# A change to a kernel

A Trainium2 kernel in raw Bass. Each change is traced through the code before it is run; then its result is given, and at the end why.

## The inputs

From the reference program:

~~~python
kernel_name = 'mk_pixart_resid_d4_seqx_r8_9f5b7a'
~~~

The reference program's inputs, by name, type and shape:

~~~text
x: float32 [2, 512, 128]
cond_1024: float32 [2, 128]
ctx_1024: float32 [2, 77, 128]
mask_BxS_bf0: bool [2, 512]
mask_BxS2_bf0: bool [2, 77]
L0_xcond_q_mu: float32 [1, 1, 128]
L0_xcond_q_logsig: float32 [1, 1, 128]
L0_xcond_lnkv_g: float32 [128]
L0_xcond_lnkv_b: float32 [128]
L0_xcond_lnq_g: float32 [128]
L0_xcond_lnq_b: float32 [128]
L0_xcond_lnm_g: float32 [128]
L0_xcond_lnm_b: float32 [128]
L0_xcond_lnp_g: float32 [128]
L0_xcond_lnp_b: float32 [128]
L0_xcond_wk: float32 [128, 128]
L0_xcond_bk: float32 [128]
L0_xcond_wv: float32 [128, 128]
L0_xcond_bv: float32 [128]
L0_xcond_wq: float32 [128, 128]
L0_xcond_bq: float32 [128]
L0_xcond_wu: float32 [128, 128]
L0_xcond_bu: float32 [128]
L0_xcond_w1: float32 [128, 128]
L0_xcond_b1: float32 [128]
L0_xcond_w2: float32 [128, 128]
L0_xcond_b2: float32 [128]
L0_ffn_gate_w: float32 [8, 128]
L0_ffn_experts_gate_up: float32 [8, 352, 128]
L0_ffn_experts_down: float32 [8, 128, 176]
L0_ffn_shared_gate_w: float32 [352, 128]
L0_ffn_shared_up_w: float32 [352, 128]
L0_ffn_shared_down_w: float32 [128, 352]
L0_ffn_shared_expert_gate_w: float32 [1, 128]
L1_xcond_W_att: float32 [256, 128]
L1_xcond_V_att: float32 [128, 1]
L1_xcond_Wi: float32 [256, 384]
L1_xcond_Uh: float32 [128, 384]
L1_xcond_b: float32 [384]
L1_ffn_router_w: float32 [128, 16]
L1_ffn_expert_bias: float32 [16]
L1_ffn_shared_w1: float32 [1, 128, 512]
L1_ffn_shared_w2: float32 [1, 128, 512]
L1_ffn_shared_w3: float32 [1, 512, 128]
L1_ffn_routed_w1: float32 [16, 128, 128]
L1_ffn_routed_w2: float32 [16, 128, 128]
L1_ffn_routed_w3: float32 [16, 128, 128]
L2_xcond_attn1_wq: float32 [128, 1024]
L2_xcond_attn1_wk: float32 [128, 1024]
L2_xcond_attn1_wv: float32 [128, 1024]
L2_xcond_attn1_wo: float32 [1024, 128]
L2_xcond_attn1_bo: float32 [128]
L2_xcond_attn2_wq: float32 [128, 1024]
L2_xcond_attn2_wk: float32 [128, 1024]
L2_xcond_attn2_wv: float32 [128, 1024]
L2_xcond_attn2_wo: float32 [1024, 128]
L2_xcond_attn2_bo: float32 [128]
L2_xcond_ff_w1: float32 [128, 1024]
L2_xcond_ff_b1: float32 [1024]
L2_xcond_ff_w2: float32 [512, 128]
L2_xcond_ff_b2: float32 [128]
L2_xcond_norm1_w: float32 [128, 256]
L2_xcond_norm1_b: float32 [256]
L2_xcond_norm2_w: float32 [128, 256]
L2_xcond_norm2_b: float32 [256]
L2_xcond_norm3_w: float32 [128, 256]
L2_xcond_norm3_b: float32 [256]
L2_ffn_fast_b: float32 [16, 16]
L2_ffn_w_fc: float32 [512, 128]
L2_ffn_w_proj: float32 [128, 512]
L2_ffn_u: float32 [512, 16]
L2_ffn_v: float32 [16, 128]
L2_ffn_gate: float32 []
L3_xcond_n1_w: float32 [6, 256, 128]
L3_xcond_n1_b: float32 [6, 256]
L3_xcond_n2_w: float32 [6, 256, 128]
L3_xcond_n2_b: float32 [6, 256]
L3_xcond_n3_w: float32 [6, 256, 128]
L3_xcond_n3_b: float32 [6, 256]
L3_xcond_qkv_w: float32 [6, 384, 128]
L3_xcond_so_w: float32 [6, 128, 128]
L3_xcond_cq_w: float32 [6, 128, 128]
L3_xcond_ck_w: float32 [6, 128, 128]
L3_xcond_cv_w: float32 [6, 128, 128]
L3_xcond_co_w: float32 [6, 128, 128]
L3_xcond_f1_w: float32 [6, 512, 128]
L3_xcond_f1_b: float32 [6, 512]
L3_xcond_f2_w: float32 [6, 128, 512]
L3_xcond_f2_b: float32 [6, 128]
L3_ffn_g1: float32 [128]
L3_ffn_g2: float32 [128]
L3_ffn_Wq: float32 [128, 128]
L3_ffn_Wkc: float32 [32, 128]
L3_ffn_Wvc: float32 [32, 128]
L3_ffn_Wo: float32 [128, 128]
L3_ffn_Wr: float32 [8, 128]
L3_ffn_expert_bias: float32 [8]
L3_ffn_sW1: float32 [128, 128]
L3_ffn_sW2: float32 [128, 128]
L3_ffn_sW3: float32 [128, 128]
L3_ffn_eW1: float32 [8, 128, 128]
L3_ffn_eW2: float32 [8, 128, 128]
L3_ffn_eW3: float32 [8, 128, 128]
~~~

## The kernel

This version passes the check below. Parts that the changes do not touch are left out, as marked.

~~~python
import concourse.bass as bass
from concourse import mybir
from contextlib import ExitStack
import math
import numpy as np
F32 = mybir.dt.float32
BF16 = mybir.dt.bfloat16
U8 = mybir.dt.uint8
ALU = mybir.AluOpType
ACT = mybir.ActivationFunctionType
AX = mybir.AxisListType.X
AXY = mybir.AxisListType.XY
B, T, D, S = 2, 512, 128, 77
NT = B * T
P = 128
TT = T // P
NTT = NT // P
# ... lines 18 to 25 left out
class Steps:
    def __init__(self, k, stage, lanes, lead=0, **steps):
        self.sems, self.place, self.size, self.lead, self.lanes = {}, {}, {}, lead, lanes
        for engine, names in steps.items():
            names = names.split()
            self.size[engine] = len(names)
            for lane in range(lanes):
                self.sems[engine, lane] = k.semaphore(f"{stage}_{engine}_{lane}")
            for i, name in enumerate(names):
                assert name not in self.place, name
                self.place[name] = (engine, i)
    def sem(self, name, lane=0):
        return self.sems[self.place[name][0], lane], 1
    def at(self, name, lane=0, round=0):
        engine, i = self.place[name]
        return self.sems[engine, lane], round * self.size[engine] + (i + 1 + self.lead * self.size[engine])
    def prime(self, eng, engine):
        for lane in range(self.lanes):
            eng.sem_inc(self.sems[engine, lane], self.lead * self.size[engine])
class Core:
    def __init__(self, nc, ctx, dram, layout):
        def sb(name, shape, dt=F32):
            return ctx.enter_context(nc.sbuf_tensor(name, shape, dt))
# ... lines 49 to 52 left out
        self.cond = sb("condT", [P, B])
# ... lines 54 to 56 left out
        self.ident = sb("ident", [P, P])
# ... lines 58 to 62 left out
        self.ps = ctx.enter_context(nc.psum_tensor("ps", [P, 8, 512], F32))
        self.signals = []
    def semaphore(self, name):
        self.signals.append(self.nc.alloc_semaphore(name))
        return self.signals[-1]
# ... lines 68 to 73 left out
    def weights(self, ctx, pack):
        rows = self.layout[pack]
        whole = ctx.enter_context(self.nc.sbuf_tensor("w_" + pack, [P, sum(n for _, _, n in rows)], F32))
        parts, at = {}, 0
# ... lines 78 to 83 left out
def center_pe(k, pe, st, name, src, width, banks, ready, weights=None):
# ... lines 85 to 88 left out
def variance_pe(k, pe, st, name, width, banks, sq=None, rnd=0):
# ... lines 90 to 94 left out
def square_act(k, act, st, name, width, banks, sq=None, rnd=0, shift=0.0):
# ... lines 96 to 100 left out
def rstd_act(k, act, st, name, width, banks, rstd=None, rnd=0):
# ... lines 102 to 109 left out
def norm_dve(k, dve, st, name, dst, width, banks, rstd=None, rnd=0, shift=None):
# ... lines 111 to 120 left out
def ln_pe(k, pe, st, name, src, width, banks, lanes, ready, rnd=0):
# ... lines 122 to 129 left out
def ln_act(k, act, st, name, width, banks, lanes, rnd=0):
# ... lines 131 to 142 left out
def ln_dve(k, dve, st, name, src, dst, width, banks, lanes, rnd=0, affine=None):
# ... lines 144 to 156 left out
def setup_stage(k, packs):
    nc = k.nc
    with ExitStack() as ctx:
        made = k.semaphore("constants_made")
        landed = k.semaphore("inputs_landed")
        block = ctx.enter_context(nc.Block())
        @block.sync
        def _(sp):
            sp.dma_start(k.x[:], k.dram["x"]).then_inc(landed, 16)
            sp.dma_start(k.ctxT[:], k.dram["ctx"]).then_inc(landed, 16)
            sp.dma_start(k.cond[:], k.dram["cond"]).then_inc(landed, 16)
# ... lines 168 to 171 left out
        def _(pool):
            nc.gpsimd.memset(k.ident[:], 0.0).then_inc(made, 1)
            nc.gpsimd.memset(k.mean_w[:], 1.0 / D).then_inc(made, 1)
# ... lines 175 to 180 left out
            nc.gpsimd.tensor_tensor(k.center[:], k.ident[:], k.mean_w[:], ALU.subtract).then_inc(made, 1)
# ... lines 182 to 197 left out
def store_stage(k, out):
    nc = k.nc
    with ExitStack() as ctx:
        stored = k.semaphore("result_stored")
# ... lines 202 to 206 left out
def slots_stage(k, w):
    nc, ps = k.nc, k.ps
    ROUNDS = 3
    SCALE = math.sqrt(D)
    with ExitStack() as ctx:
        def sb(name, shape, dt=F32):
            return ctx.enter_context(nc.sbuf_tensor("s0_" + name, shape, dt))
# ... lines 214 to 217 left out
        identb, ones3 = sb("identb", [P, P], BF16), sb("ones3", [P, T], BF16)
# ... lines 219 to 221 left out
        top, ssum = sb("top", [P, B]), sb("ssum", [P, B])
# ... lines 223 to 226 left out
        pre = Steps(k, "s0pre", 2,
                    pe="x.cent c.cent x.var c.var key val wqk cc vw ct", act="x.sq c.sq x.ln x.rstd c.ln c.rstd",
                    dve="x.norm c.norm c.affine kT vT kraw kk cs hi rest mid3 rest2 lo vws slots crow xb")
        st = Steps(k, "s0", 2,
                   pe="q.cent q.var logit colsum upd m.cent m.var w1 w2 p.cent p.var",
                   act="q.sq q.ln q.rstd e cs.ln cs.inv m.sq m.ln m.rstd gelu p.sq p.ln p.rstd",
                   dve="q.norm top inv attn updn mid m.norm w2o p.norm slots")
        end = k.semaphore("s0_added")
        block = ctx.enter_context(nc.Block())
        @block.gpsimd
        def _(pool):
            nc.gpsimd.memset(ones3[:], 1.0).then_inc(*one.sem("ones3"))
            nc.gpsimd.tensor_copy(identb[:], k.ident[:]).then_inc(*one.sem("identb"))
            pool.wait_ge(*one.at("identb"))
        @block.tensor
        def _(pe):
# ... lines 243 to 255 left out
            for r in range(ROUNDS):
# ... lines 257 to 269 left out
                if r == 0:
# ... lines 271 to 274 left out
                    for c in range(B):
                        pe.wait_ge(*pre.at("cs", c))
                        M(ps[0:S, 2 + 4 * c, 0:D], vT[:, c], w["wu"], start=True, stop=True).then_inc(*pre.sem("vw", c))
                    pe.wait_ge(*one.at("identb"))
                    for c in range(B):
                        pe.wait_ge(*pre.at("vws", c))
                        M(ps[0:3, 2 + 4 * c, 0:S], c3[0:S, c], identb[0:S, 0:S], start=True, stop=True).then_inc(*pre.sem("ct", c))
# ... lines 282 to 303 left out
        def _(act):
            A = nc.scalar.activation
            nc.scalar.preload_act_table_set("natural_log_exp_and_others")
            A(sig[:], w["q_logsig"], ACT.Exp).then_inc(*one.sem("sig"))
# ... lines 308 to 312 left out
            for r in range(ROUNDS):
                square_act(k, act, st, "q", T, QB, rnd=r, shift=cb[:, min(r, 1):min(r, 1) + 1])
                rstd_act(k, act, st, "q", T, QB, rnd=r)
                for c in range(B):
                    act.wait_ge(*st.at("top", c, r))
                    A(e[0:S, c], ps[0:S, 2 + 4 * c], ACT.Exp, bias=top[0:S, c:c + 1], accum_out=ssum[0:S, c:c + 1])\
                        .then_inc(*st.sem("e", c))
                for c in range(B):
                    act.wait_ge(*st.at("colsum", c, r))
                    A(rsum[:, c], ps[:, 3 + 4 * c], ACT.Ln).then_inc(*st.sem("cs.ln", c))
                    act.wait_ge(*st.at("cs.ln", c, r))
                    A(rsum[:, c], rsum[:, c], ACT.Exp, scale=-1.0).then_inc(*st.sem("cs.inv", c))
# ... lines 325 to 327 left out
                for c in range(B):
                    act.wait_ge(*st.at("w1", c, r))
                    A(hid[:, c], ps[:, 1 + 4 * c], ACT.Gelu, bias=b1p[:, 0:1]).then_inc(*st.sem("gelu", c))
# ... lines 331 to 334 left out
        def _(dve):
# ... lines 336 to 346 left out
            V.tensor_tensor(base[:], k.cond[:], w["b2"].broadcast_to([P, B]), ALU.add).then_inc(*one.sem("base"))
# ... lines 348 to 366 left out
            for c in range(B):
                rest = cs[0:S, c:c + 1]
                dve.wait_ge(*pre.at("cs", c))
                V.tensor_copy(c3[0:S, c, 0:1], rest).then_inc(*pre.sem("hi", c))
                dve.wait_ge(*pre.at("hi", c))
                V.tensor_tensor(rest, rest, c3[0:S, c, 0:1], ALU.subtract).then_inc(*pre.sem("rest", c))
                dve.wait_ge(*pre.at("rest", c))
                V.tensor_copy(c3[0:S, c, 1:2], rest).then_inc(*pre.sem("mid3", c))
                dve.wait_ge(*pre.at("mid3", c))
                V.tensor_tensor(rest, rest, c3[0:S, c, 1:2], ALU.subtract).then_inc(*pre.sem("rest2", c))
                dve.wait_ge(*pre.at("rest2", c))
                V.tensor_copy(c3[0:S, c, 2:3], rest).then_inc(*pre.sem("lo", c))
            for c in range(B):
                dve.wait_ge(*pre.at("vw", c))
                dve.wait_ge(*pre.at("lo", c))
                V.tensor_copy(vw[0:S, c], ps[0:S, 2 + 4 * c, 0:D]).then_inc(*pre.sem("vws", c))
# ... lines 383 to 387 left out
            for r in range(ROUNDS):
                norm_dve(k, dve, st, "q", lambda c: y[:, c], T, QB, rnd=r, shift=cb[:, min(r, 1):min(r, 1) + 1])
                for c in range(B):
                    dve.wait_ge(*st.at("logit", c, r))
                    V.tensor_reduce(top[0:S, c:c + 1], ps[0:S, 2 + 4 * c], AX, ALU.max, negate=True).then_inc(*st.sem("top", c))
# ... lines 393 to 422 left out
def norm_stage(k, label, dst=None, gains=None, w=None, b=None):
    nc, ps = k.nc, k.ps
    dst = k.xn if dst is None else dst
    BANKS = ((0, 2), (4, 6))
    with ExitStack() as ctx:
        st = Steps(k, label, 2, pe=LNC_PE.format("x"), act=LN_ACT.format("x"), dve=LNC_DVE.format("x"))
# ... lines 429 to 445 left out
        def _(dve):
            norm_dve(k, dve, st, "x", lambda c: dst[:, c], T, BANKS)
            if n:
                dve.wait_ge(*ga.at("emb"))
                nc.vector.tensor_tensor(gains[:], ps[:, 1, 0:n * B].rearrange("p (j b) -> p j b", b=B),
                                        b.unsqueeze(2).broadcast_to([P, n, B]), ALU.add).then_inc(*ga.sem("bias"))
                dve.wait_ge(*ga.at("bias"))
# ... lines 453 to 457 left out
class Experts:
    def __init__(self, k, ctx, label, dram):
# ... lines 460 to 463 left out
        self.landed = [k.semaphore(f"{label}_experts_landed{i}") for i in range(len(self.parts))]
# ... lines 465 to 469 left out
def moe_stage(k, label, kind, E, I, n_shared, experts, w):
    nc, ps = k.nc, k.ps
    N = E + n_shared
# ... lines 473 to 475 left out
    with ExitStack() as ctx:
        def sb(name, shape, dt=F32):
            return ctx.enter_context(nc.sbuf_tensor(f"{label}_{name}", shape, dt))
        logit, sel, eq, pick1, pick2 = (sb(n, [P, NTT, E]) for n in ("logit", "sel", "eq", "pick1", "pick2"))
        gate, rest = sb("gate", [P, NTT, N]), sb("rest", [P, NTT, N])
# ... lines 481 to 486 left out
        identb = sb("identb", [P, P], BF16)
# ... lines 488 to 498 left out
        th = sb("th", [P, 3, T])
        h, bg = sb("h", [P, NR, T]), sb("bg", [P, 3, T])
        st = Steps(k, label, 1, pe=" ".join(f"g{u} u{u}" for u in range(NU)), act=" ".join(f"t{u}" for u in range(NU)))
# ... lines 502 to 505 left out
        filled = k.semaphore(f"{label}_filled")
        turned = k.semaphore(f"{label}_turned")
        rows_in = k.semaphore(f"{label}_rows_in")
        ended = k.semaphore(f"{label}_ended")
# ... lines 510 to 551 left out
        def _(act):
# ... lines 553 to 558 left out
            if kind == "sigmoid":
                act.wait_ge(*rt.at("logits"))
                nc.scalar.activation(logit[:], lg[:, :, 0:E], ACT.Tanh, scale=0.5).then_inc(*rt.sem("prob"))
# ... lines 562 to 564 left out
            if kind == "scores":
                nc.scalar.activation(sg[:], lg[:, :, E], ACT.Tanh, scale=0.5).then_inc(*rt.sem("shared_tanh"))
            for u in range(NU + LAG):
# ... lines 568 to 580 left out
                nc.scalar.activation(th[:, u % 3], ps[:, GB[u % 2]], ACT.Tanh, scale=0.5).then_inc(*st.sem(f"t{u}"))
# ... lines 582 to 584 left out
        def _(pool):
            G = nc.gpsimd
            G.tensor_copy(identb[:], k.ident[:]).then_inc(filled, 1)
            G.tensor_tensor(third[:], k.ident[0:NG, 0:N], k.ident[0:NG, N:2 * N], ALU.add).then_inc(filled, 1)
            pool.wait_ge(filled, 2)
            G.tensor_tensor(third[:], third[:], k.ident[0:NG, 2 * N:3 * N], ALU.add).then_inc(filled, 1)
# ... lines 591 to 593 left out
            if N * I < cuts * P:
                G.memset(take[:, N * I:], 0.0).then_inc(filled, 1)
# ... lines 596 to 598 left out
            for u in range(NU):
                pool.wait_ge(*ac.at(f"c{u}"))
                pool.wait_ge(*fr.at(f"p{u}"))
                G.tensor_tensor(h[:, u % NR], h[:, u % NR], bg[:, u % 3], ALU.mult).then_inc(*dn.sem(f"h{u}"))
        @block.vector
        def _(dve):
# ... lines 605 to 607 left out
            def wide(a):
                return a[:].unsqueeze(2).broadcast_to([P, NTT, E])
            def over_tokens(a):
                return a.unsqueeze(1).broadcast_to([P, NTT, E])
            def silu(u):
# ... lines 613 to 615 left out
                V.scalar_tensor_tensor(out=h[:, u % NR], in0=th[:, u % 3], scalar=1.0, in1=ps[:, GB[u % 2]], op0=ALU.add, op1=ALU.mult)\
# ... lines 617 to 629 left out
            def pick_best(name, top, pick):
                step(name + ".max", V.tensor_reduce(top[:], sel[:], AX, ALU.max))
                step(name + ".eq", V.tensor_tensor(eq[:], sel[:], wide(top), ALU.is_equal))
                step(name + ".rank", V.tensor_tensor(eq[:], eq[:], over_tokens(w["rank"]), ALU.mult))
                step(name + ".first", V.tensor_reduce(first[:], eq[:], AX, ALU.max))
                step(name + ".pick", V.tensor_tensor(pick[:], eq[:], wide(first), ALU.is_equal))
            if kind == "sigmoid":
                dve.wait_ge(*rt.at("prob"))
                step("score", V.tensor_scalar(logit[:], logit[:], 0.5, 0.5, ALU.mult, ALU.add))
                step("sel", V.tensor_tensor(sel[:], logit[:], over_tokens(w["bias"]), ALU.add))
            else:
                dve.wait_ge(*rt.at("logits"))
                if kind == "renorm":
                    step("lg", V.tensor_tensor(logit[:], lg[:, :, 0:E], over_tokens(w["bias"]), ALU.add))
                else:
                    step("lg", V.tensor_copy(logit[:], lg[:, :, 0:E]))
                step("max", V.tensor_reduce(top1[:], logit[:], AX, ALU.max))
                step("sub", V.tensor_tensor(logit[:], logit[:], wide(top1), ALU.subtract))
                dve.wait_ge(*rt.at("prob"))
                step("sum", V.tensor_reduce(tot[:], logit[:], AX, ALU.add))
                step("inv", V.reciprocal(tot[:], tot[:]))
                step("score", V.tensor_tensor(logit[:], logit[:], wide(tot), ALU.mult))
# ... lines 652 to 655 left out
            if kind == "renorm":
                step("gap", V.tensor_tensor(first[:], top2[:], top1[:], ALU.subtract))
# ... lines 658 to 662 left out
                step("g2", V.tensor_tensor(pick2[:], pick2[:], wide(top2), ALU.mult))
                step("gates", V.tensor_tensor(gate[:, :, 0:E], pick1[:], pick2[:], ALU.add))
            else:
                step("both", V.tensor_tensor(pick1[:], pick1[:], pick2[:], ALU.add))
                step("gates", V.tensor_tensor(gate[:, :, 0:E], pick1[:], logit[:], ALU.mult))
            if kind == "scores":
                dve.wait_ge(*rt.at("shared_tanh"))
                step("shared", V.tensor_scalar(gate[:, :, E:N], sg[:].unsqueeze(2).broadcast_to([P, NTT, n_shared]),
                                               0.5, 0.5, ALU.mult, ALU.add))
            else:
                step("shared", V.memset(gate[:, :, E:N], 1.0))
            step("p0", V.tensor_copy(parts[:, :, 0], gate[:]))
            step("r0", V.tensor_tensor(rest[:], gate[:], parts[:, :, 0], ALU.subtract))
            step("p1", V.tensor_copy(parts[:, :, 1], rest[:]))
            step("p2", V.tensor_tensor(parts[:, :, 2], rest[:], parts[:, :, 1], ALU.subtract))
            for u in range(taken[1], NU):
                silu(u)
                times_up(u)
            for c in range(B):
                dve.wait_ge(*down.at(f"y{NU - B + c}"))
                V.tensor_tensor(k.x[:, c], k.x[:, c], ps[:, YB[c]], ALU.add).then_inc(ended, 1)
            dve.wait_ge(ended, 2)
def gru_stage(k, w):
    nc, ps = k.nc, k.ps
# ... lines 687 to 721 stand in the diff
                for c in range(B):
                    nc.tensor.matmul(ps[:, 4 * c, 0:S], w["att_e"], k.ctxT[:, c], start=True, stop=True).then_inc(*pre.sem("encp", c))
                for g in range(3):
                    for c in range(B):
                        if g:
                            pe.wait_ge(*pre.at(f"c{g - 1}_s", c))
                        nc.tensor.matmul(ps[:, 4 * c + 1, 0:S], w["wic"][:, g * D:(g + 1) * D], k.ctxT[:, c],
                                         start=True, stop=True).then_inc(*pre.sem(f"c{g}", c))
                for g in range(3):
                    for c in range(B):
                        if g >= 2:
                            pe.wait_ge(*ev.at(("ax" if c else "gx") + str(g - 2)))
                        nc.tensor.matmul(ps[:, 4 * c + 2 + g % 2], w["wix"][:, g * D:(g + 1) * D], k.xn[:, c],
                                         start=True, stop=True).then_inc(*pre.sem(f"g{g}", c))
                pe.wait_ge(*pre.at("encp_s", 0))
                pe.wait_ge(*ev.at("identb"))
                for i in range(12):
                    nc.tensor.matmul(ps[:, 0], identb[:], warm[:], start=True, stop=True)
            @block.scalar
            def _(act):
# ... lines 742 to 758 stand in the diff
                for c in range(B):
                    dve.wait_ge(*pre.at("encp", c))
                    V.tensor_copy(encp[:, c], ps[:, 4 * c, 0:S]).then_inc(*pre.sem("encp_s", c))
                for g in range(3):
                    for c in range(B):
                        dve.wait_ge(*pre.at(f"c{g}", c))
# ... lines 765 to 826 stand in the diff
                def tanh(c, t):
# ... lines 828 to 833 stand in the diff
                def candidate(c, t):
                    act.wait_ge(*st.at("zr", c, t))
# ... lines 836 to 842 stand in the diff
                    if t:
                        candidate(1, t - 1)
                    exp(0, t)
                    tanh(1, t)
                    candidate(0, t)
                    exp(1, t)
                candidate(1, T - 1)
            @block.vector
            def _(dve):
                V = nc.vector
                def weigh(name, g, c):
                    V.scalar_tensor_tensor(out=used[:, c, g], in0=encg[:, g, c], scalar=1.0, in1=e[:, c], op0=ALU.mult, op1=ALU.mult,
                                           accum_out=mac[:, c, g:g + 1]).then_inc(*st.sem(name, c))
                def fma(name, c, out, a, scalar, b):
# ... lines 857 to 881 stand in the diff
                    top(0, t)
                    if t:
                        update(1, t - 1)
                    mix(0, t)
                    top(1, t)
# ... lines 887 to 920 stand in the diff
    PAIRS4 = H4 // 2
    with ExitStack() as ctx:
        def sb(name, shape, dt=F32):
            return ctx.enter_context(nc.sbuf_tensor(f"{label}_{name}", shape, dt))
        q, key = sb("q", [P, B, T]), sb("k", [P, B, T])
        v = sb("v", [P, B, TT, DK4])
        ncol, nb, row = sb("ncol", [P, B, TT, H4]), sb("nb", [P, B, TT, H4, DK4], BF16), sb("row", [P, B, T], BF16)
        identb, onesb = sb("identb", [P, P], BF16), sb("onesb", [P, P], BF16)
        ex = sb("ex", [P, TT, PAIRS4, 2, T])
        inv, o = sb("inv", [P, B, T]), sb("o", [P, B, T])
        added = sb("added", [P, B, PAIRS4, 2, T])
        SUMS, TOTALS = 6, 7
        order = [("a", 0, t) for t in range(TT)] + [("th", 0, 0)]
        for t in range(TT):
            order += [("b", 0, t), ("a", 1, t)] + ([("v", 0, t - 1)] if t else [])
        order += [("v", 0, TT - 1), ("th", 1, 0), ("tot", 0, 0), ("b", 1, 0), ("w", 0, 0)]
        for t in range(1, TT):
            order += [("b", 1, t), ("v", 1, t - 1)]
        order += [("v", 1, TT - 1), ("tot", 1, 0), ("w", 1, 0)]
        two = [(t, p) for t in range(TT) for p in range(PAIRS4)]
        names = " ".join
        pe_steps = names(names(f"{what}{c}.{t}.{p}" for p in range(PAIRS4)) if what in "ab" else f"{what}{c}.{t}" for what, c, t in order)
        st = Steps(k, label, 1, pe="q0 k0 v0 q1 k1 v1 " + pe_steps,
                   act="qc0 qc1 " + names(names(f"e{c}.{t}.{p}" for t, p in two) + f" ln{c} inv{c}" for c in range(B)),
# ... lines 945 to 948 left out
        for what, c, t in order:
            if what in "ab":
                uses += [(what, c, t, p) for p in range(PAIRS4)]
            elif what in ("th", "w"):
# ... lines 953 to 956 left out
        def readers(what, c, t=0, p=0):
# ... lines 958 to 960 left out
            return ({"a": f"m{pc}.{pt}.{pp}", "b": f"e{pc}.{pt}.{pp}", "th": f"rc{pc}", "w": f"res{pc}"}[past],)
        filled = k.semaphore(f"{label}_filled")
        block = ctx.enter_context(nc.Block())
        def head(h):
            return slice(DK4 * h, DK4 * h + DK4)
        @block.gpsimd
        def _(pool):
            nc.gpsimd.memset(nb[:], 0.0).then_inc(filled, 1)
            nc.gpsimd.memset(onesb[:], 1.0).then_inc(filled, 1)
            nc.gpsimd.tensor_copy(identb[:], k.ident[:]).then_inc(filled, 1)
            pool.wait_ge(filled, 3)
        @block.tensor
        def _(pe):
# ... lines 974 to 981 left out
            for what, c, t in order:
                if what in ("a", "b"):
# ... lines 984 to 988 left out
                    tile = slice(t * P, (t + 1) * P)
# ... lines 990 to 1000 left out
                    if what == "b":
                        for p in range(PAIRS4):
                            for i in range(2):
                                d, at = slice(DK4 * (2 * p + i), DK4 * (2 * p + i) + 2), bank(what, c, t, p) + i
                                mm = M(ps[:, at], onesb[d], row[d, c], start=False, stop=True, tile_position=(DK4 * (2 * p + i), 0))
                            mm.then_inc(*st.sem(f"b{c}.{t}.{p}"))
                elif what == "th":
# ... lines 1008 to 1013 left out
                    mm.then_inc(*st.sem(f"th{c}.0"))
                elif what == "v":
# ... lines 1016 to 1019 left out
                    for p in range(PAIRS4):
                        pe.wait_ge(*st.at(f"e{c}.{t}.{p}"))
                        for i in range(2):
                            mm = M(ps[head(2 * p + i), SUMS], v[:, c, t], ex[:, t, p, i], start=(t == 0), stop=(t == TT - 1),
                                   skip_group_check=True)
# ... lines 1025 to 1038 left out
        def _(act):
            A = nc.scalar.activation
            for c in range(B):
                act.wait_ge(*st.at(f"q{c}"))
                A(q[:, c], ps[:, 2 * c], ACT.Copy).then_inc(*st.sem(f"qc{c}"))
            for c in range(B):
                for t, p in two:
# ... lines 1046 to 1050 left out
                    A(ex[:, t, p], ps[:, at:at + 2], ACT.Exp, scale=SCALE).then_inc(*st.sem(f"e{c}.{t}.{p}"))
                act.wait_ge(*st.at(f"tot{c}.0"))
                A(inv[:, c], ps[:, TOTALS], ACT.Ln).then_inc(*st.sem(f"ln{c}"))
                act.wait_ge(*st.at(f"ln{c}"))
                A(inv[:, c], inv[:, c], ACT.Exp, scale=-1.0).then_inc(*st.sem(f"inv{c}"))
        @block.vector
        def _(dve):
# ... lines 1058 to 1064 left out
            def maxima(c):
# ... lines 1066 to 1077 left out
                V.tensor_tensor(nb[:, c, :, :, 1], ncol[:, c], nb[:, c, :, :, 0], ALU.subtract).then_inc(*st.sem(f"lo{c}"))
                dve.wait_ge(*st.at(f"th{c}.0"))
                V.tensor_copy(row[:, c], ps[:, bank("th", c)]).then_inc(*st.sem(f"rc{c}"))
# ... lines 1081 to 1098 left out
def add_stage(k, label, dst, src):
    nc = k.nc
    with ExitStack() as ctx:
        added = k.semaphore(f"{label}_added")
# ... lines 1103 to 1107 left out
def transformer2_stage(k, w):
    nc, ps = k.nc, k.ps
# ... lines 1110 to 1127 left out
    with ExitStack() as ctx:
        def sb(name, shape, dt=F32):
            return ctx.enter_context(nc.sbuf_tensor("t2_" + name, shape, dt))
# ... lines 1131 to 1133 left out
        center, identb = sb("center", [P, P]), sb("identb", [P, P], BF16)
# ... lines 1135 to 1147 left out
        KW, NKT, BIAS = {"s": P, "x": S}, {"s": TT, "x": 1}, {"s": w["attn1_bo"], "x": w["attn2_bo"]}
# ... lines 1149 to 1165 left out
        st = Steps(k, "t2", 1, pe=lane_steps("pe"), act=lane_steps("act"), dve=lane_steps("dve"))
        def done(part, of, u, n=0):
            return st.at(f"{of}.{part}{u}.{n}")
        def signal(part, of, u, n=0):
            return st.sem(f"{of}.{part}{u}.{n}")
# ... lines 1171 to 1177 left out
        for what, of, u, n in program("pe"):
# ... lines 1179 to 1181 left out
            size, reader, part, rn = use
# ... lines 1183 to 1197 left out
        filled = k.semaphore("t2_filled")
        landed = [k.semaphore(f"t2_landed{i}") for i in range(3)]
# ... lines 1200 to 1209 left out
        def _(pe):
            M = nc.tensor.matmul
            for what, of, u, n in program("pe"):
# ... lines 1213 to 1251 left out
                elif what == "th":
# ... lines 1253 to 1255 left out
                    mm.then_inc(*signal("th", of, u))
# ... lines 1257 to 1274 left out
                elif what == "v":
                    kw, last = KW[of], NKT[of] - 1
# ... lines 1277 to 1301 left out
                else:
                    pe.wait_ge(*done("fu", of, u, n))
                    M(ps[:, place["fo", of, u, 0]], w["ff_w2"][:, n * D:(n + 1) * D], fu[:, u, n], start=(n == 0), stop=(n == NB - 1),
                      skip_group_check=True).then_inc(*signal("fo", of, u, n))
        @block.scalar
        def _(act):
            A = nc.scalar.activation
            table = None
            for what, of, u, n in program("act"):
# ... lines 1311 to 1318 left out
                if what == "sq":
                    act.wait_ge(*done("mean", of, u))
                    A(k.sq[:, u], ps[:, place["mean", of, u, 0]], ACT.Square).then_inc(*signal("sq", of, u))
                elif what == "rstd":
                    act.wait_ge(*done("var", of, u))
                    A(k.rstd[:, u], ps[:, place["var", of, u, 0]], ACT.Ln, bias=k.eps[:, 0:1]).then_inc(*signal("ln", of, u))
                    act.wait_ge(*done("ln", of, u))
                    A(k.rstd[:, u], k.rstd[:, u], ACT.Exp, scale=-0.5).then_inc(*signal("rstd", of, u))
                elif what in ("kc", "qc", "vc"):
                    part = what[0] + "p"
                    act.wait_ge(*done(part, of, u))
# ... lines 1330 to 1333 left out
                    A(dst, src.rearrange("p (t n) -> p t n", t=TT) if what == "vc" else src, ACT.Copy).then_inc(*signal(what, of, u))
                elif what == "e":
# ... lines 1336 to 1342 left out
                    A(ex[0:kw, slot[of, u, n]], ps[0:kw, at:at + 2], ACT.Exp, scale=SCALE).then_inc(*signal("e", of, u, n))
                elif what == "inv":
# ... lines 1345 to 1350 left out
                    A(inv[:], ps[:, TOTALS], ACT.Ln).then_inc(*signal("lnsum", of, u))
                    act.wait_ge(*done("lnsum", of, u))
                    A(inv[:], inv[:], ACT.Exp, scale=-1.0).then_inc(*signal("inv", of, u))
                else:
                    act.wait_ge(*done("fg", of, u, n))
                    A(gl[:, u, n], ps[:, place["fg", of, u, n]], ACT.Gelu, bias=w["ff_b1"][:, NB + n:NB + n + 1]).then_inc(*signal("g", of, u, n))
        @block.vector
        def _(dve):
            V = nc.vector
            V.tensor_copy(identb[:], k.ident[:]).then_inc(filled, 1)
            V.tensor_tensor(center[:], k.ident[:], k.mean_w[:], ALU.subtract).then_inc(filled, 1)
            V.tensor_tensor(pick[:], k.ident[0:4, 0:2], k.ident[0:4, 2:4], ALU.add).then_inc(filled, 1)
            dve.wait_ge(filled, 3)
            for h in range(2):
                fill = V.tensor_scalar(sel[:, h], k.ones[0:4, :], pick[:, h:h + 1], None, ALU.mult)
            fill.then_inc(filled, 1)
            for what, of, u, n in program("dve"):
# ... lines 1368 to 1375 left out
                elif what in ("kc", "vc"):
                    kw, part = KW[of], what[0] + "p"
                    dve.wait_ge(*done(part, of, u))
# ... lines 1379 to 1385 left out
                elif what == "m":
                    at = place["a", of, u, n]
                    dve.wait_ge(*done("a", of, u, n))
                    if of == "s":
                        V.tensor_reduce(ncol[of][:, r, n], ps[:, at:at + 2], AX, ALU.max, negate=True).then_inc(*signal("m", of, u, n))
# ... lines 1391 to 1394 left out
                elif what == "hl":
# ... lines 1396 to 1398 left out
                    V.tensor_tensor(nb[of][:, r, :, 2:4], ncol[of][:, r], nb[of][:, r, :, 0:2], ALU.subtract).then_inc(*signal("lo", of, u))
                elif what == "rc":
                    dve.wait_ge(*done("th", of, u))
                    V.tensor_copy(row[of][:, r], ps[0:4, place["th", of, u, 0]]).then_inc(*signal("rc", of, u))
# ... lines 1403 to 1439 left out
class Stacks:
    def __init__(self, k, ctx):
        def sb(name, shape, dt=F32):
            return ctx.enter_context(k.nc.sbuf_tensor("t6_" + name, shape, dt))
# ... lines 1444 to 1447 left out
        self.center, self.identb = sb("center", [P, P]), sb("identb", [P, P], BF16)
def ternary_stage(k, w, stacks):
    nc, ps = k.nc, k.ps
# ... lines 1451 to 1453 left out
    G = len(groups)
    NG = 6 * NL3
    with ExitStack() as ctx:
        def sb(name, shape, dt=F32):
            return ctx.enter_context(nc.sbuf_tensor("t5_" + name, shape, dt))
        absw, wq = sb("absw", [P, HID5]), sb("wq", [P, G, HID5])
        asum, scale, inv = sb("asum", [P, G]), sb("scale", [P, G]), sb("inv", [P, G])
# ... lines 1461 to 1470 left out
        st = Steps(k, "t5", 2, pe="v b h0 h1 h2 h3 out", act="relu0 relu1 relu2 relu3",
                   dve="vs bs sq0 sq1 sq2 sq3 res")
        norms_in, masks_in, masks_made, rows_in = (k.semaphore("t6_" + n) for n in ("norms_in", "masks_in", "masks_made", "rows_in"))
        zeroed, consts = k.semaphore("t6_zeroed"), k.semaphore("t6_consts")
# ... lines 1475 to 1492 left out
        def _(pool):
# ... lines 1494 to 1505 left out
            nc.gpsimd.tensor_copy(stacks.identb[:], k.ident[:]).then_inc(consts, 1)
            nc.gpsimd.tensor_tensor(stacks.center[:], k.ident[:], k.mean_w[:], ALU.subtract).then_inc(consts, 1)
# ... lines 1508 to 1521 left out
        def _(dve):
            V = nc.vector
            def ternary(g):
# ... lines 1525 to 1532 left out
                V.tensor_tensor(q, q, a, ALU.subtract).then_inc(*prep.sem(f"q{g}"))
# ... lines 1534 to 1544 left out
            V.tensor_scalar(scale[:], scale[:], 1e-5, None, ALU.max).then_inc(*prep.sem("scale"))
# ... lines 1546 to 1627 left out
def transformer3_stage(k, w, stacks):
    nc, ps = k.nc, k.ps
    SCALE = 1.0 / math.sqrt(DH3)
    G = H3 // 4
# ... lines 1632 to 1746 left out
    with ExitStack() as ctx:
        def sb(name, shape, dt=F32):
            return ctx.enter_context(nc.sbuf_tensor("t6_" + name, shape, dt))
        gains, qst, kst, kxt, va, vx, center, identb = (stacks.gains, stacks.qst, stacks.kst, stacks.kxt, stacks.va, stacks.vx,
# ... lines 1751 to 1759 left out
        part = sb("part", [P, B, 2, 3, T], BF16)
# ... lines 1761 to 1768 left out
        NKT = {"s": TT, "x": 1}
# ... lines 1770 to 1791 left out
        st = Steps(k, "t6", 2, pe=lane_steps("pe"), act=lane_steps("act"), dve=lane_steps("dve"), pool=lane_steps("pool"))
# ... lines 1793 to 1892 left out
        def _(pe):
            M = nc.tensor.matmul
            for item in program("pe"):
# ... lines 1896 to 1986 left out
                else:
                    pe.wait_ge(*st.at(f"fg{n}", c, l))
                    M(ps[:, bank("fo", "f", c, l)], wf[:, l % 2, DFF3 + n * D:DFF3 + (n + 1) * D], hid[:, n], start=(n == 0), stop=(n == NB - 1),
                      skip_group_check=True).then_inc(*st.sem(f"ffo{n}", c))
        @block.scalar
        def _(act):
            A = nc.scalar.activation
# ... lines 1994 to 2046 left out
        def _(dve):
            V = nc.vector
            split = {"s": None, "x": None}
# ... lines 2050 to 2135 left out
    nc, ps = k.nc, k.ps
    with ExitStack() as ctx:
        e = ctx.enter_context(nc.sbuf_tensor(label + "_eps", [P, 1], F32))
        st = Steps(k, label, 2, pe="ms", act="sq ln rstd", dve="out", pool="eps")
# ... lines 2140 to 2273 left out
        at = 0
# ... lines 2275 to 2286 left out
        cut = full.reshape(3, n, P, D)
# ... lines 2288 to 2327 left out
~~~

## The check

Each version is built for the chip and then run in the instruction-level simulator with its race detector on. The run must end, and the outputs must be finite and agree with the reference within bounds. A version can fail by a data race, a semaphore race, a deadlock, NaN or inf, wrong values, a read of memory that it has not written, or a refusal by the build. The simulator fills memory that was never written with NaN and refuses most reads of bytes that still belong to an earlier tile.

## Change 1, to the kernel above

~~~diff
--- before.py
+++ after.py
@@ -687,35 +687,27 @@
     with ExitStack() as ctx:
         def sb(name, shape, dt=F32):
             return ctx.enter_context(nc.sbuf_tensor("g_" + name, shape, dt))
-        gx = sb("gx", [P, B, T, 3])
+        gx = sb("gx", [P, B, 3, T])
         encp = sb("encp", [P, B, S])
         encg = sb("encg", [P, 3, B, S])
         identb = sb("identb", [P, P], BF16)
-        gxs = sb("gxs", [P, 3, B, T, 3], BF16)
-        encs = sb("encs", [P, 3, B, S], BF16)
+        zero = sb("zero", [P, 1])
         uhh = sb("uhh", [P, D])
         vrep = sb("vrep", [P, P])
-        h = [sb(f"h{i}", [P, B]) for i in range(2)]
+        vrepb = sb("vrepb", [P, P], BF16)
+        hist = sb("hist", [P, B, T + 1])
+        dh = [sb(f"dh{i}", [P, B]) for i in range(2)]
         th, e = sb("th", [P, B, S]), sb("e", [P, B, S])
         used = sb("used", [P, B, 3, S])
         ntop, esum, sinv = sb("ntop", [P, B]), sb("esum", [P, B]), sb("sinv", [P, B])
         mac = sb("mac", [P, B, 3])
         zr, tzr = sb("zr", [P, B, 2]), sb("tzr", [P, B, 2])
         hin, hh = sb("hin", [P, B]), sb("hh", [P, B])
-        z1, omz, zh = sb("z1", [P, B]), sb("omz", [P, B]), sb("zh", [P, B])
+        omz = sb("omz", [P, B])
         warm = sb("warm", [P, T], BF16)
-        SLICE, SPLIT = 16, 5
-        sliced = k.semaphore("g_sliced")
-        def split_slice(eng, i, j):
-            at = slice(i * SLICE, (i + 1) * SLICE)
-            rest, part = gx[:, :, at], gxs[:, j // 2, :, at]
-            if j % 2:
-                return eng.tensor_tensor(rest, rest, part, ALU.subtract)
-            return eng.tensor_copy(part, rest)
         with ExitStack() as pctx:
             pre = Steps(k, "gpre", 2, pe="encp c0 c1 c2 g0 g1 g2", dve="encp_s c0_s c1_s c2_s")
-            ev = Steps(k, "gev", 1, dve="gx0 gx1 gx2", act="ax0 ax1 ax2", pool="h0 warm identb uhh vrep0 vrep1")
-            split = k.semaphore("g_split")
+            ev = Steps(k, "gev", 1, dve="gx0 gx1 gx2", act="ax0 ax1 ax2", pool="h0 warm identb uhh vrep0 vrep1 vrepb zero")
             block = pctx.enter_context(nc.Block())
             @block.tensor
             def _(pe):
@@ -742,17 +734,21 @@
                 nc.scalar.preload_act_table(ACT.Tanh)
                 for g in range(3):
                     act.wait_ge(*pre.at(f"g{g}", 1))
-                    nc.scalar.activation(gx[:, 1, :, g], ps[:, 6 + g % 2], ACT.Identity, bias=w["bi"][:, g:g + 1])\
+                    nc.scalar.activation(gx[:, 1, g], ps[:, 6 + g % 2], ACT.Identity, bias=w["bi"][:, g:g + 1])\
                         .then_inc(*ev.sem(f"ax{g}"))
+                act.wait_ge(*ev.at("ax2"))
             @block.gpsimd
             def _(pool):
-                nc.gpsimd.tensor_copy(h[0][:], k.cond[:]).then_inc(*ev.sem("h0"))
+                nc.gpsimd.tensor_copy(hist[:, :, 0], k.cond[:]).then_inc(*ev.sem("h0"))
                 nc.gpsimd.memset(warm[:], 1.0).then_inc(*ev.sem("warm"))
                 nc.gpsimd.tensor_copy(identb[:], k.ident[:]).then_inc(*ev.sem("identb"))
                 nc.gpsimd.tensor_scalar(uhh[:], w["uh"][:, 2 * D:3 * D], 0.5, None, ALU.mult).then_inc(*ev.sem("uhh"))
                 for c in range(B):
                     nc.gpsimd.tensor_copy(vrep[:, 64 * c:64 * c + 64], w["v"].broadcast_to([P, 64])).then_inc(*ev.sem(f"vrep{c}"))
                 pool.wait_ge(*ev.at("vrep1"))
+                nc.gpsimd.tensor_copy(vrepb[:], vrep[:]).then_inc(*ev.sem("vrepb"))
+                nc.gpsimd.memset(zero[:], 0.0).then_inc(*ev.sem("zero"))
+                pool.wait_ge(*ev.at("zero"))
             @block.vector
             def _(dve):
                 V = nc.vector
@@ -765,62 +761,56 @@
                         V.tensor_copy(encg[:, g, c], ps[:, 4 * c + 1, 0:S]).then_inc(*pre.sem(f"c{g}_s", c))
                 for g in range(3):
                     dve.wait_ge(*pre.at(f"g{g}", 0))
-                    V.tensor_scalar(gx[:, 0, :, g], ps[:, 2 + g % 2], w["bi"][:, g:g + 1], None, ALU.add).then_inc(*ev.sem(f"gx{g}"))
-                dve.wait_ge(*pre.at("encp_s", B - 1))
-                for i in range(3):
-                    V.tensor_copy(encs[:, i], encp[:]).then_inc(split, 1)
-                    dve.wait_ge(split, 2 * i + 1)
-                    if i < 2:
-                        V.tensor_tensor(encp[:], encp[:], encs[:, i], ALU.subtract).then_inc(split, 1)
-                        dve.wait_ge(split, 2 * i + 2)
+                    V.tensor_scalar(gx[:, 0, g], ps[:, 2 + g % 2], w["bi"][:, g:g + 1], None, ALU.add).then_inc(*ev.sem(f"gx{g}"))
                 dve.wait_ge(*ev.at("gx2"))
-                dve.wait_ge(*ev.at("ax2"))
-                for j in range(SPLIT):
-                    split_slice(V, 0, j).then_inc(sliced, 1)
-                    dve.wait_ge(sliced, j + 1)
-        att = [ps[:, 3 * c, 0:S] for c in range(B)]
-        score = [ps[:, 3 * c + 1, 0:S] for c in range(B)]
-        G = [ps[:, 3 * c + 2, 0:3 * P].rearrange("p (g n) -> p g n", n=P) for c in range(B)]
-        st = Steps(k, "g", 2, pe="att score gates", act="tanh exp tzr cand",
-                   dve="top sinv r z hm zr in h", pool="z1 omz zh saved")
+        SPAN = P
+        att = [ps[:, 4 * c, 0:S] for c in range(B)]
+        score = [ps[:, 4 * c + 1, 0:S] for c in range(B)]
+        rough = [ps[:, 4 * c + 3, 0:S] for c in range(B)]
+        upper = [th[:, c].bitcast(BF16).rearrange("p (s h) -> p s h", h=2)[:, :, 1] for c in range(B)]
+        gates = [ps[:, 4 * c + 2, 0:3 * SPAN].rearrange("p (g n) -> p g n", n=SPAN) for c in range(B)]
+        plain = [ps[:, 4 * c + 2, 3 * SPAN:3 * SPAN + 1] for c in range(B)]
+        st = Steps(k, "g", 2, pe="att rough score gates", act="tanh exp tzr cand",
+                   dve="top sinv r z zr hm in dh", pool="omz h")
+        summed = k.semaphore("g_summed")
         with nc.Block() as block:
             @block.tensor
             def _(pe):
                 M = nc.tensor.matmul
-                def open_att(c):
-                    for i in range(3):
-                        M(att[c], identb[:], encs[:, i, c], start=(i == 0), stop=False, skip_group_check=True)
+                def moved(c, t, n):
+                    a = hist[:, c, t:t + 1] if t % SPAN == 0 else dh[t % 2][:, c:c + 1]
+                    return a.broadcast_to([P, n])
                 def attend(c, t):
-                    if t:
-                        pe.wait_ge(*st.at("h", c, t - 1))
-                    M(att[c], w["att_h"], h[t % 2][:, c:c + 1].broadcast_to([P, S]), start=False, stop=True,
-                      skip_group_check=True).then_inc(*st.sem("att", c))
-                def recur(c, t, g, weights, last=False):
-                    return M(G[c][:, g], weights, h[t % 2][:, c:c + 1].broadcast_to([P, P]), start=False, stop=last,
+                    if t % SPAN == 0:
+                        if t:
+                            pe.wait_ge(*st.at("h", c, t - 1))
+                        M(att[c], k.ident[:], encp[:, c], start=True, stop=False, skip_group_check=True)
+                    else:
+                        pe.wait_ge(*st.at("dh", c, t - 1))
+                    M(att[c], w["att_h"], moved(c, t, S), start=False, stop=True, skip_group_check=True).then_inc(*st.sem("att", c))
+                def fill(c, t):
+                    for g in range(3):
+                        M(gates[c][:, g], k.ident[:], gx[:, c, g, t:t + SPAN], start=(g == 0), stop=False, skip_group_check=True)
+                    M(plain[c], k.ident[:], zero[:], start=False, stop=False, skip_group_check=True)
+                def recur(c, t, g):
+                    return M(gates[c][:, g], w["uh"][:, g * D:(g + 1) * D], moved(c, t, SPAN), start=False, stop=False,
                              skip_group_check=True)
-                def open_gates(c, t):
-                    if t and t % SLICE == 0 and c == 0:
-                        pe.wait_ge(sliced, SPLIT * (t // SLICE + 1))
-                    for i in range(3):
-                        M(G[c][:, :, 0], identb[:], gxs[:, i, c, t:t + 1].rearrange("p o g -> p (o g)"),
-                          start=(i == 0), stop=False, skip_group_check=True)
-                    recur(c, t, 1, w["uh"][:, D:2 * D])
-                def close_gates(c, t):
-                    recur(c, t, 0, w["uh"][:, 0:D])
-                    recur(c, t, 2, uhh[:], last=True).then_inc(*st.sem("gates", c))
+                def recur_candidate(c, t):
+                    M(ps[:, 4 * c + 2, 2 * SPAN:3 * SPAN + 1], uhh[:], moved(c, t, SPAN + 1), start=False, stop=True,
+                      skip_group_check=True).then_inc(*st.sem("gates", c))
                 def scores(c, t):
                     pe.wait_ge(*st.at("tanh", c, t))
-                    M(score[c], vrep[:], th[:, c], start=True, stop=True).then_inc(*st.sem("score", c))
-                for c in range(B):
-                    open_att(c)
+                    M(rough[c], vrepb[:], upper[c], start=True, stop=True, skip_group_check=True).then_inc(*st.sem("rough", c))
+                    M(score[c], vrep[:], th[:, c], start=True, stop=True, skip_group_check=True).then_inc(*st.sem("score", c))
                 for t in range(T):
                     for c in range(B):
                         attend(c, t)
-                        open_gates(c, t)
+                        if t % SPAN == 0:
+                            fill(c, t)
+                        recur(c, t, 1)
+                        recur(c, t, 0)
                         scores(c, t)
-                        close_gates(c, t)
-                        if t + 1 < T:
-                            open_att(c)
+                        recur_candidate(c, t)
             @block.scalar
             def _(act):
                 A = nc.scalar.activation
@@ -828,6 +818,7 @@
                     act.wait_ge(*st.at("att", c, t))
                     A(th[:, c], att[c], ACT.Tanh).then_inc(*st.sem("tanh", c))
                 def exp(c, t):
+                    act.wait_ge(*st.at("score", c, t))
                     act.wait_ge(*st.at("top", c, t))
                     A(e[:, c], score[c], ACT.Exp, bias=ntop[:, c:c + 1], accum_out=esum[:, c:c + 1])\
                         .then_inc(*st.sem("exp", c))
@@ -836,7 +827,7 @@
                     A(tzr[:, c], zr[:, c], ACT.Tanh, scale=0.5).then_inc(*st.sem("tzr", c))
                     act.wait_ge(*st.at("in", c, t))
                     act.wait_ge(*st.at("tzr", c, t))
-                    A(hh[:, c:c + 1], G[c][:, 2, 1:2], ACT.Tanh, bias=hin[:, c:c + 1], scale=tzr[:, c, 1:2])\
+                    A(hh[:, c:c + 1], plain[c], ACT.Tanh, bias=hin[:, c:c + 1], scale=tzr[:, c, 1:2])\
                         .then_inc(*st.sem("cand", c))
                 for t in range(T):
                     tanh(0, t)
@@ -857,25 +848,26 @@
                     V.scalar_tensor_tensor(out=out, in0=a, scalar=scalar, in1=b, op0=ALU.mult, op1=ALU.add)\
                         .then_inc(*st.sem(name, c))
                 def top(c, t):
-                    dve.wait_ge(*st.at("score", c, t))
-                    V.tensor_reduce(ntop[:, c:c + 1], score[c], AX, ALU.max, negate=True).then_inc(*st.sem("top", c))
+                    dve.wait_ge(*st.at("rough", c, t))
+                    V.tensor_reduce(ntop[:, c:c + 1], rough[c], AX, ALU.max, negate=True).then_inc(*st.sem("top", c))
                 def mix(c, t):
                     dve.wait_ge(*st.at("exp", c, t))
                     V.reciprocal(sinv[:, c:c + 1], esum[:, c:c + 1]).then_inc(*st.sem("sinv", c))
                     weigh("r", 1, c)
                     weigh("z", 0, c)
-                    weigh("hm", 2, c)
                     dve.wait_ge(*st.at("gates", c, t))
                     dve.wait_ge(*st.at("z", c, t))
-                    fma("zr", c, zr[:, c], mac[:, c, 0:2], sinv[:, c:c + 1], G[c][:, 0:2, 0])
+                    fma("zr", c, zr[:, c], mac[:, c, 0:2], sinv[:, c:c + 1], gates[c][:, 0:2, t % SPAN])
+                    weigh("hm", 2, c)
                     dve.wait_ge(*st.at("hm", c, t))
-                    fma("in", c, hin[:, c:c + 1], mac[:, c, 2:3], sinv[:, c:c + 1], G[c][:, 2, 0:1])
+                    fma("in", c, hin[:, c:c + 1], mac[:, c, 2:3], sinv[:, c:c + 1], gates[c][:, 2, t % SPAN:t % SPAN + 1])
                 def update(c, t):
-                    if t >= 2:
-                        dve.wait_ge(*st.at("saved", c, t - 2))
-                    dve.wait_ge(*st.at("zh", c, t))
+                    if t:
+                        dve.wait_ge(*st.at("h", c, t - 1))
+                    dve.wait_ge(*st.at("omz", c, t))
                     dve.wait_ge(*st.at("cand", c, t))
-                    fma("h", c, h[1 - t % 2][:, c:c + 1], hh[:, c:c + 1], omz[:, c:c + 1], zh[:, c:c + 1])
+                    V.scalar_tensor_tensor(out=dh[1 - t % 2][:, c:c + 1], in0=hh[:, c:c + 1], scalar=hist[:, c, t:t + 1],
+                                           in1=omz[:, c:c + 1], op0=ALU.subtract, op1=ALU.mult).then_inc(*st.sem("dh", c))
                 for t in range(T):
                     if t:
                         mix(1, t - 1)
@@ -887,34 +879,28 @@
                     update(0, t)
                 mix(1, T - 1)
                 update(1, T - 1)
+                for c in range(B):
+                    dve.wait_ge(*st.at("h", c, T - 1))
+                    V.tensor_tensor(k.x[:, c], k.x[:, c], hist[:, c, 1:T + 1], ALU.add).then_inc(summed, 1)
+                dve.wait_ge(summed, B)
             @block.gpsimd
             def _(pool):
-                def factors(c, t):
+                def factor(c, t):
                     pool.wait_ge(*st.at("tzr", c, t))
-                    nc.gpsimd.tensor_scalar(z1[:, c:c + 1], tzr[:, c, 0:1], 0.5, 0.5, ALU.mult, ALU.add).then_inc(*st.sem("z1", c))
                     nc.gpsimd.tensor_scalar(omz[:, c:c + 1], tzr[:, c, 0:1], -0.5, 0.5, ALU.mult, ALU.add).then_inc(*st.sem("omz", c))
-                    pool.wait_ge(*st.at("z1", c, t))
-                    nc.gpsimd.tensor_tensor(zh[:, c:c + 1], z1[:, c:c + 1], h[t % 2][:, c:c + 1], ALU.mult).then_inc(*st.sem("zh", c))
-                def save(c, t):
-                    pool.wait_ge(*st.at("h", c, t))
-                    at = k.x[:, c, t:t + 1]
-                    nc.gpsimd.tensor_tensor(at, at, h[1 - t % 2][:, c:c + 1], ALU.add).then_inc(*st.sem("saved", c))
-                def split_next(t):
-                    i, j = t // SLICE + 1, t % SLICE // 2
-                    if i < T // SLICE and t % 2 == 0 and j < SPLIT:
-                        if j:
-                            pool.wait_ge(sliced, SPLIT * i + j)
-                        split_slice(nc.gpsimd, i, j).then_inc(sliced, 1)
+                def advance(c, t):
+                    pool.wait_ge(*st.at("dh", c, t))
+                    nc.gpsimd.tensor_tensor(hist[:, c, t + 1:t + 2], hist[:, c, t:t + 1], dh[1 - t % 2][:, c:c + 1], ALU.add)\
+                        .then_inc(*st.sem("h", c))
                 for t in range(T):
                     for c in range(B):
                         if t:
-                            save(c, t - 1)
-                        factors(c, t)
-                    split_next(t)
+                            advance(c, t - 1)
+                        factor(c, t)
                 for c in range(B):
-                    save(c, T - 1)
+                    advance(c, T - 1)
                 for c in range(B):
-                    pool.wait_ge(*st.at("saved", c, T - 1))
+                    pool.wait_ge(*st.at("h", c, T - 1))
 def shared_attention(k, label, src, w):
     nc, ps = k.nc, k.ps
     SCALE = 1.0 / math.sqrt(DK4)
~~~

### Trace

1. Hunks in order.
- Buffers: `gx` becomes [P, B, 3, T]. `gxs`, `encs`, `h`, `z1`, `zh`, `sliced` and `split` go. `zero`, `vrepb`, `hist` [P, B, T+1] and `dh` (two of [P, B]) come.
- First block: ACT and DVE write the new `gx` layout. Pool writes `hist[:, :, 0]`, `vrepb` and `zero`. ACT gains a wait on `ax2`.
- Second block PE: banks are now 4c (`att`), 4c+1 (`score`), 4c+2 (`gates`, `plain`) and 4c+3 (`rough`). Sums stay open for `SPAN` = 128 steps and are fed by `dh`.
- ACT: `exp` also waits on `score`; `cand` reads `plain`.
- DVE: `top` reads `rough`; `hm` moves after `zr`; `update` writes `dh`; `k.x` is added at the end.
- Pool: `factor` writes `omz`; `advance` writes `hist[t+1]` and signals `h`.

2. Is every new operand written before it is read? `hist[:, :, 0]`, `uhh`, `vrepb` and `zero` are Pool writes of the first block, and Pool ends on `pool.wait_ge(*ev.at("zero"))`. `vrepb` reads `vrep` after `pool.wait_ge(*ev.at("vrep1"))`. `gx` halves end on waits for `gx2` (DVE) and `ax2` (ACT). `encp` is written earlier in the DVE's FIFO than `gx2`. The removed `split` and `sliced` waits leave together with their increments. These inputs are complete when the second block begins.

3. Are the PSUM shapes legal? `gates` takes columns 0 to 383 and `plain` column 384: 385 × 4 = 1540 bytes of a 2048-byte bank. The candidate matmul writes 256 to 384, which is 129 columns, matching `moved(c, t, SPAN + 1)`. `upper[c]` is 77 bf16 values at a step of two, over `th`'s high halves, against bf16 `vrepb`. No line here breaks a rule.

4. Do the accumulation bits behave? `fill` has `start=(g == 0)`. By the Trainium skill's PSUM page, a first matmul clears the bits of the whole bank on the written quadrants, so g = 1, g = 2 and `plain` find clear bits and overwrite. Later `start=False` matmuls add. `att` restarts alone in bank 4c with `start=True` on `encp`. Each bank holds only its own lane's group, so no other group's bits are cleared.

5. Is the arithmetic right? At t = 0 every column receives U·hist[0]; at t = 1 every column receives U·dh(0), where dh = (hh − h)·omz and h' = h + dh. Column t therefore holds gx[t] + U·h(t) when read at step t. For the candidate, 0.5·Uh + 0.5·Uh·tanh equals r·Uh. `rough` only shifts the exponent, and `esum` uses the same shift. At t = 128 the fill restarts from `hist[:, c, 128]`. Values would agree.

6. Are buffers reused safely for t = 1 to 127? `dh[1 - t % 2]` is overwritten by `update(c, t)`. Its old readers are PE step t−1 and `advance(c, t-2)`. `update` waits on `cand(t)`, which follows `zr` and `gates(t)`, later than PE step t−1; it also waits on `h(c, t-1)`, later than `advance(c, t-2)`. PE writes bank 4c+2 at step t only after `dh(c, t-1)`, which follows `cand(t-1)`, the last reader. `rough` and `score` are rewritten after `tanh(t)`, behind the same chain. Those reuses are ordered.

7. Do the step counts match program order? Per lane, PE goes att, rough, score, gates. DVE goes top, sinv, r, z, zr, hm, in, dh. Pool goes omz(0), h(0), omz(1), h(1). Each agrees with the name strings, so `at("h", c, t-1)` means Pool count 2t and `at("omz", c, t)` means 2t+1.

8. Can every wait be met on the first trips? At t = 0, PE `attend(0, 0)` has no wait. ACT runs tanh(0,0), exp(0,0), tanh(1,0), candidate(0,0), exp(1,0). Pool runs factor(0,0), then factor(1,0), which waits on `tzr(1,0)`. That increment belongs to `candidate(1, 0)`, issued by ACT in trip t = 1 after `tanh(0, 1)`. `tanh(0, 1)` waits on `att(0, 1)`, and PE at t = 1 waits on `dh(0, 0)`, a DVE step from `update(0, 0)`. That needs `omz(0,0)` and `cand(0,0)`, both already issued. So `tanh(0, 1)` proceeds, `candidate(1, 0)` runs and Pool is released. Pool lags here, but PE does not depend on it directly.

9. Does that still hold at t = 128, where PE does depend on Pool? `attend(0, 128)` has t % SPAN == 0 and waits `pe.wait_ge(*st.at("h", c, t - 1))`, that is h(0, 127).
- `h(0, 127)` comes from `advance(0, 127)`. In Pool's loop, `advance(c, t - 1)` for c = 0 is in trip t = 128, so it comes after all of trip 127.
- Trip 127's last item is `factor(1, 127)`, which begins with `pool.wait_ge(*st.at("tzr", c, t))`, so it needs tzr(1, 127).
- `tzr(1, 127)` is issued only in `candidate(1, 127)`. ACT's loop has `tanh(0, t)` and then `if t: candidate(1, t - 1)`, so this comes in trip 128 after `tanh(0, 128)`.
- `tanh(0, 128)` begins with `act.wait_ge(*st.at("att", c, t))`, so it needs att(0, 128).
- `att(0, 128)` is signalled by the `w["att_h"]` matmul in `attend(0, 128)`, behind the wait on h(0, 127).

10. Is there any escape from that ring? The waits sit in each engine's own instruction stream, so Pool cannot reach `advance(0, 127)` past `factor(1, 127)`, and ACT cannot reach `candidate(1, 127)` past `tanh(0, 128)`. No other instruction increments lane 0's `h` or lane 1's `tzr` counts, and `Steps` is built with no `lead`. T = 512 and SPAN = P = 128, so t = 128 is reached. The ring is PE → Pool → ACT → PE, whatever the timing.

11. Remaining places. `advance` reads `hist[t]`, written by `advance(t-1)`; its wait on `dh(c, t)` follows DVE's wait on `h(c, t-1)`, so the read is ordered. The final `k.x` sum waits on `h(c, 511)`, which is sound in itself but lies beyond the stall.

12. Weighing. Operands, accumulation, values and reuse close for the first 128 steps, with no race or unwritten read found there. The ring at t = 128 is certain on every schedule and is the first fault met. The forecast is that the run stops in the GRU stage, with PE waiting for h(0, 127), ACT for att(0, 128) and Pool for tzr(1, 127).

Verdict before the run: it deadlocks (chance of passing: 4 in 100).

### Result

The version deadlocked.

~~~text
DeadlockException: Deadlock detected!
simulate(): machine quiescent with 57 timeline(s) still parked — deadlock:
  core 0 I-12493: parked on SemWait { wait: SyncWait { sync_type: semaphore, id: 123, ant_name: Some("g_pe_0"), wait_mode: sem_ge_imm, wait_value: Some(513), wait_reg: None }, receive_overhead_ns: 8 }
  core 0 I-24270: parked on SemWait { wait: SyncWait { sync_type: semaphore, id: 123, ant_name: Some("g_pe_0"), wait_mode: sem_ge_imm, wait_value: Some(514), wait_reg: None }, receive_overhead_ns: 7 }
  core 0 I-37587: parked on SemWait { wait: SyncWait { sync_type: semaphore, id: 126, ant_name: Some("g_act_1"), wait_mode: sem_ge_imm, wait_value: Some(511), wait_reg: None }, receive_overhead_ns: 35 }
[cut]
~~~

## Trying a fix

Step 9 found this ring. On `g_pe_0`, 513 is att(0, 128) and 514 rough(0, 128); on `g_act_1`, 511 is tzr(1, 127). PE's own line is cut. Pool must issue `advance(0, 127)` before `factor(1, 127)`, so each advance belongs directly behind its own factor.

~~~diff
--- before.py
+++ after.py
@@ -895,9 +895,6 @@
                 for t in range(T):
                     for c in range(B):
-                        if t:
-                            advance(c, t - 1)
                         factor(c, t)
-                for c in range(B):
-                    advance(c, T - 1)
+                        advance(c, t)
                 for c in range(B):
                     pool.wait_ge(*st.at("h", c, T - 1))
~~~

Pool now issues h(0, 127) before it waits for tzr(1, 127), so att(0, 128) can follow. `advance(1, t)` needs `update(1, t)`, which needs only lane 0's rough at t + 1, and that is already reachable. Per lane the order omz, h is unchanged, so every count holds. What the stall hid, the refills at 128, 256 and 384 and the final sum, remains a small risk; h orders those reads and bank rewrites. Passing is likely. Chance of passing: 90 in 100.

The patched version passed the check.

The run confirms that the ring is gone and that the refills and the final sum, which the stall hid, pass; the patched version was not run on a chip. The patch cures, and no factor is made to wait for a dh that comes later than its own tzr: other waits already put each dh before the next factor's tzr.

"Pool must" is too strong: ACT could instead issue `candidate(1, t - 1)` before `tanh(0, t)` and also `candidate(0, t)` before `tanh(1, t)`. The first swap alone leaves a second ring: PE waits for h(1, 127), Pool's `advance(1, 127)` stands behind `factor(0, 128)` and its wait for tzr(0, 128), and ACT's `candidate(0, 128)` stands behind `tanh(1, 128)`, which waits for att(1, 128). The trace and the try name only the first ring; the patch breaks both. "needs only lane 0's rough" omits `update`'s waits on `h`, `omz` and `cand`.

## Why change 1 failed

The rule comes from the code and the message: each engine's stream waits in order.

The old `attend` waited on `h` too, but there DVE's `update` produced it. For `h(0, t)` that `update` needed Pool's `zh(0, t)` and `saved(0, t - 2)`, and both stood ahead of `factors(1, t)` in Pool's queue.

A chip would hang as well, since its engines have separate streams joined by semaphores (not run).

The trace in hindsight. The trace's forecast was right, and step 9 decided it. The wait on `h` is not among the printed lines; it follows from the code.

Step 10 has one false phrase: "No other instruction increments lane 0's `h`". `Steps.sem` gives one semaphore per engine and lane, so `omz` increments the same Pool semaphore, and `tanh` and `exp` share `g_act_1`. Recounted, lane 0's Pool count stands at 128 + 127 = 255 against 256 for `h(0, 127)`, and `g_act_1` at 510 against 511. The ring still holds.

Steps 2 to 7, on operands, sums and reuse, are not settled by the deadlocked run. The patched version keeps those lines and passes, which supports them in the simulator only.

To carry over. When a periodic branch makes an engine wait on a different producer, run that exact trip by hand through every engine's issue order, including the other lane's instructions queued ahead of the producer.
